# A change to a kernel

A Trainium2 kernel in raw Bass. Each change is traced through the code before it is run; then its result is given, and at the end why.

## The reference

~~~python
import numpy as np
import jax
import jax.numpy as jnp
def _softmax(x, axis=-1):
    return jax.nn.softmax(x, axis=axis)
def _gelu(x):
    return jax.nn.gelu(x, approximate=True)
def _silu(x):
    return jax.nn.silu(x)
def _sigmoid(x):
    return jax.nn.sigmoid(x)
def _layernorm(x, axis=-1, eps=1e-05):
    m = jnp.mean(x, axis=axis, keepdims=True)
    v = jnp.var(x, axis=axis, keepdims=True)
    return (x - m) / jnp.sqrt(v + eps)
def _scatter_add(tgt, idx, src, axis=0):
    return tgt.at[idx].add(src)
def _segment_sum(src, seg, n):
    return jax.ops.segment_sum(src, seg, n)
kernel_name = 'mk_rec_standalone_d1_rec_r8_120f6f'
def setup_inputs(seed: int=0):
    np.random.seed(seed)
    _w = jnp.asarray
    def _rec_inputs():
        import jax
        import jax.numpy as jnp
        _rk = jax.random.key(seed)
        r_x = -0.000611745 + 1.00059 * jax.random.normal(jax.random.fold_in(_rk, 1), (2048, 39, 16), jnp.float32)
        return r_x
    r_x = _rec_inputs()
    def _L0_rec_setup():
        import jax, jax.numpy as jnp
        import numpy as np
        key = jax.random.key(seed)
        k1, k2, k3 = jax.random.split(key, 3)
        B, M, D = (512, 39, 16)
        H = [128, 128]
        x = jax.random.normal(k1, (B, M, D), dtype=jnp.float32)
        W0 = jax.random.normal(k2, (1, M * M, H[0]), dtype=jnp.float32) * 0.05
        W1 = jax.random.normal(k3, (1, M * H[0], H[1]), dtype=jnp.float32) * 0.05
        return {'x': x, 'W0': W0, 'W1': W1}
    _L0_rec_all = _L0_rec_setup()
    _L0_rec_in = {k: v for k, v in _L0_rec_all.items() if k in ('W0', 'W1')}
    del _L0_rec_all
    return {'r_x': r_x, 'L0_rec_W0': _L0_rec_in['W0'], 'L0_rec_W1': _L0_rec_in['W1']}
def reference(r_x, L0_rec_W0, L0_rec_W1):
    import jax
    import jax.numpy as jnp
    def _L0_rec_ref(x, W0, W1):
        import jax, jax.numpy as jnp
        import numpy as np
        m = x.shape[1]
        x0 = x
        xk = x
        outs = []
        for W in (W0, W1):
            Hk = xk.shape[1]
            Hn = W.shape[-1]
            Wr = W.reshape(m, Hk, Hn)
            xk = jnp.einsum('bid,bjd,ijh->bhd', x0, xk, Wr)
            outs.append(xk)
        result = jnp.concatenate(outs, axis=1)
        return jnp.sum(result, axis=-1)
    y = _L0_rec_ref(r_x, L0_rec_W0, L0_rec_W1)
    return y
_drawn_inputs = setup_inputs
def setup_inputs(seed=0):
    import zlib
    import numpy as np
    out = dict(_drawn_inputs(seed))
    spreads = {}
    factors = {}
    for name, (base, spread) in spreads.items():
        noise = np.random.default_rng([zlib.crc32(name.encode()), seed]).standard_normal(out[name].shape)
        drawn = base * np.exp(spread * noise) if base else spread * noise
        out[name] = jnp.asarray(drawn.astype(out[name].dtype))
    for name, factor in factors.items():
        out[name] = (out[name] * factor).astype(out[name].dtype)
    return out
~~~

## The kernel

This version passes the check below. Parts that the changes do not touch are left out, as marked.

~~~python
from contextlib import ExitStack
import numpy as np
import concourse.bass as bass
from concourse import mybir
F32 = mybir.dt.float32
F32R = mybir.dt.float32r
ALU = mybir.AluOpType
COPY = mybir.ActivationFunctionType.Copy
SQUARE = mybir.ActivationFunctionType.Square
P = 128
B, M, D = 2048, 39, 16
H = 128
GC = 512
NG = B * D // GC
NT = 6
FULL = NT
TILES = NT + 1
LOADED = range(NT)
LEFT = range(18, 30)
PICKED = range(14, 34)
SUB = 32
LO_ROW = 2 * SUB
NQ = GC // P
BQ = P // D
GB = GC // D
MI = M + 1
CB = 8
NB = CB * GC // D
NCH = NG // CB
IB = MI // CB
CP = CB // 2
DVE_PROD = (0, 2, 3, 5)
DVE_LOW = (0, 2, 3)
POOL_PROD = (1, 4)
POOL_LOW = (1, 4, 5)
PSUM_F = {0: 0, 2: 1, 3: 0}
BEFORE_IN_F = {0: (-1, 3), 2: (-1, 2), 3: (0, 0)}
SBUF_F = {5: 0, 1: 1, 4: 2}
ORDER = (*range(NT), FULL, FULL)
HIGH = (0, 1, 2, 4, 3, 5)
NU = NT // 2
W0_PART = 4
W0_FROM = {0: 1, W0_PART: 2, FULL: 3}
# ... lines 44 to 52 stand in the diff
    return min(-(-row // NW), PIECES)
def pair_slots():
    pairs = [(i, j) for i in range(M) for j in range(i, M) if i != j or i not in LEFT]
    cap = {v: len(range(v, P, M)) * len(LOADED) for v in range(M)}
    held = {v: [] for v in cap}
    def settle(pair, tried):
        for v in pair:
            if v in tried:
                continue
            tried.add(v)
            if len(held[v]) < cap[v]:
                held[v].append(pair)
                return True
            for other in held[v]:
                if settle(other, tried):
                    held[v].remove(other)
                    held[v].append(pair)
                    return True
        return False
    for pair in pairs:
        assert settle(pair, set())
    free = {v: [(t, m) for t in LOADED for m in range(v, P, M)] for v in cap}
    return [(*free[v].pop(), v, i + j - v) for v, got in held.items() for i, j in sorted(got)]
def left_rows(u):
    n = len(PICKED)
    for k, i in enumerate(LEFT):
        yield SUB * u + PICKED.index(i), i, "high"
        yield SUB * u + n + k, i, "weight's low"
        yield LO_ROW + SUB * u + PICKED.index(i), i, "low"
def build(nc, xa, xb, xd, xpairs, w0a, w0b, w1, ident, out):
    with ExitStack() as ctx:
        def sb(name, shape, dt=F32):
            return ctx.enter_context(nc.sbuf_tensor(name, shape, dt))
        def ps(name, shape):
            return ctx.enter_context(nc.psum_tensor(name, shape, F32))
        def sem(name):
            return ctx.enter_context(nc.semaphore(name))
        w0h = sb("w0h", [P, NT, H], F32R)
        w0l = sb("w0l", [P, NT, H], F32R)
        w0q = sb("w0q", [P, 2, H], F32R)
        w1h = sb("w1h", [P, M, H], F32R)
        w1l = sb("w1l", [P, M, H], F32R)
        gh = sb("gh", [P, MI * NB], F32R)
        gl = sb("gl", [P, MI * NB], F32R)
        xs = sb("xs", [P, 2, GC])
        xr = sb("xr", [P, 2, NT, GC])
        xp = sb("xp", [P, GC])
        sq = sb("sq", [P, GC], F32R)
        fs = sb("fs", [P, len(SBUF_F), GC])
        fh = sb("fh", [P, NT, GC], F32R)
        fl = sb("fl", [P, NT, GC], F32R)
        x1 = sb("x1", [P, GC])
        x1th = sb("x1th", [P, NQ, H], F32R)
        x1tl = sb("x1tl", [P, NQ, H], F32R)
        xdr = sb("xdr", [P, 2, NQ, MI])
        xdhl = sb("xdhl", [P, 2, 2, NQ, 2, MI], F32R)
        xbd = sb("xbd", [P, 2, BQ, NQ, 2, MI], F32R)
        outs = sb("outs", [P, 2, NB])
        idn = sb("idn", [P, P])
        acc = ps("acc", [P, GC])
        fin = ps("fin", [P, GC])
        pg = ps("pg", [P, 2, GC])
        turn = ps("turn", [P, GC])
# ... lines 116 to 122 stand in the diff
        w0_high = sem("w0_high")
        w0_ready = sem("w0_ready")
        xbd_zero = sem("xbd_zero")
# ... lines 126 to 131 stand in the diff
        xl_ready = sem("xl_ready")
        sq_high = sem("sq_high")
        sq_ready = sem("sq_ready")
        xd_in = sem("xd_in")
        xd_high = sem("xd_high")
        xd_low = sem("xd_low")
        xbd_in = [sem("xbd_in0"), sem("xbd_in1")]
        prod_dve = sem("prod_dve")
        prod_pool = sem("prod_pool")
        high_done = sem("high_done")
        low_dve = sem("low_dve")
        low_pool = sem("low_pool")
        main_done = sem("main_done")
        x1_ready = sem("x1_ready")
        turned = sem("turned")
        x1t_high = sem("x1t_high")
        x1t_low = sem("x1t_low")
        g_done = sem("g_done")
        g_high = sem("g_high")
        g_low = sem("g_low")
        fin_done = sem("fin_done")
        out1_ready = sem("out1_ready")
        out2_ready = sem("out2_ready")
# ... lines 155 to 160 stand in the diff
        def tile_n(g, t):
            return TILES * g + t + 1
        def nth_of(tiles, g, t):
            return len(tiles) * g + tiles.index(t) + 1
        def nth(j, gi):
            return CB // 2 * j + gi // 2 + 1
        def f_at(t):
            return fp[:, PSUM_F[t], :] if t in PSUM_F else fs[:, SBUF_F[t], :]
        def wait_product(eng, g, t):
            if t in POOL_PROD:
                eng.wait_ge(prod_pool, nth_of(POOL_PROD, g, t))
            else:
                eng.wait_ge(prod_dve, nth_of(DVE_PROD, g, t))
        def wait_high(eng, g, t):
            eng.wait_ge(high_done, nth_of(HIGH, g, t))
        def wait_low(eng, g, t):
            if t in POOL_LOW:
                eng.wait_ge(low_pool, nth_of(POOL_LOW, g, t))
            else:
                eng.wait_ge(low_dve, nth_of(DVE_LOW, g, t))
        def g_at(g_buf, odd, gi, q):
            bs = slice(q * BQ, (q + 1) * BQ)
            if odd:
                return g_buf.rearrange("p (m i b) -> p m i b", m=CB, b=GB)[:, gi % CB, :, bs]
            return g_buf.rearrange("p (u m r b) -> p m u r b", u=CB, m=CB, b=GB)[:, gi % CB, :, :, bs]
        def g_row(g_buf, odd, i):
# ... lines 187 to 194 stand in the diff
        block = ctx.enter_context(nc.Block())
        @block.sync
        def _(sp):
            def load_x(j, gi):
                sp.dma_start(xs[:, gi % 2, :], xa[CB * j + gi]).then_inc(xs_in[gi % 2], 16)
            def load_right(j, gi, u):
                sp.dma_start(xr[:, gi % 2, 2 * u:2 * u + 2, :], xb[CB * j + gi][:, 2 * u:2 * u + 2, :])\
                  .then_inc(xr_in[u][gi % 2], 16)
            def load_pair(pn):
                sp.dma_start(xp[:, :], xpairs[pn]).then_inc(xp_in, 16)
            def load_xd(g):
                sp.dma_start(xdr[:, :, :, :], xd[g]).then_inc(xd_in, 16)
            def w0a_load(k):
                sp.dma_start(w0a_raw[k], w0a[:, W0_PART * k:W0_PART * k + W0_PART, :]).then_inc(w0a_in[k], 16)
            def w0b_load(k):
                sp.dma_start(w0b_raw[k], w0b[:, W0_PART * k:W0_PART * k + W0_PART, :]).then_inc(w0b_in[k], 16)
# ... lines 211 to 222 stand in the diff
                    sp.dma_start(xbd[rows, s, b:b + 2, :, :, :].rearrange("p b q s i -> p (b q s i)").bitcast(F32),
                                 xdhl[rows, s, :, :, :, :].rearrange("p b q s i -> p (b q s i)").bitcast(F32))\
                      .then_inc(xbd_in[s], 16)
            def send(c):
# ... lines 227 to 232 stand in the diff
                    more2 = not (last and gi + 2 >= CB)
                    more3 = not (last and gi + 3 >= CB)
                    if more3:
                        wait_product(sp, g + 1, 0)
                        wait_product(sp, g + 1, 4)
                        load_x(j, gi + 3)
                        load_right(j, gi + 3, 0)
                    blocks(g, gi, first)
# ... lines 241 to 296 stand in the diff
                g = CB * j + gi
                if t == 0 and not fresh:
                    pe.wait_ge(x1_ready, g)
                if fresh and t in W0_FROM:
                    pe.wait_ge(w0_ready, W0_FROM[t])
                if t == FULL:
                    if gi % 2 == 0:
                        pe.wait_ge(sq_ready, CP * j + gi // 2 + 1)
                    nc.tensor.matmul(acc[:, :], w0q[:, gi % 2, :], sq[:, :], start=False, stop=True)\
                      .then_inc(main_done, 1)
                    return
                wait_high(pe, g, t)
                wait_low(pe, g, t)
                nc.tensor.matmul(acc[:, :], w0h[:, t, :], fh[:, t, :], start=t == 0, stop=False)
                nc.tensor.matmul(acc[:, :], w0l[:, t, :], fh[:, t, :], start=False, stop=False)
                nc.tensor.matmul(acc[:, :], w0h[:, t, :], fl[:, t, :], start=False, stop=False)\
                  .then_inc(main_done, 1)
            def fill_turn(g, fresh):
                pe.wait_ge(x1_ready, g + 1)
                if fresh:
                    pe.wait_ge(ident_in, 16)
                else:
                    pe.wait_ge(x1t_low, g)
# ... lines 320 to 334 stand in the diff
                nc.tensor.matmul(o, x1tl[:, q, :], xh, start=False, stop=True).then_inc(g_done, 1)
            def final(c, odd, rows, fresh):
                if not rows:
                    return
                if rows[0] == 0:
                    pe.wait_ge(g_low, CB * NQ * (c + 1))
# ... lines 341 to 347 stand in the diff
                    nc.tensor.matmul(o, w1h[:, i, :], h, start=i == 0, stop=False)
                    nc.tensor.matmul(o, w1l[:, i, :], h, start=False, stop=False)
                    last = nc.tensor.matmul(o, w1h[:, i, :], lo, start=False, stop=i == M - 1)
                    if i == M - 1:
                        last.then_inc(fin_done, 1)
            def last_rows(j, gi, first, second, odd, late):
                if gi and not first:
# ... lines 355 to 364 stand in the diff
                    last_rows(j, gi, first, second, odd, False)
                    main(j, gi, 0, fresh)
                    main(j, gi, 1, fresh)
                    if not (first and gi < 2):
                        for q in (2, 3):
                            g_tile(j, gi - 2, q, False)
                    main(j, gi, 2, fresh)
                    if not fresh:
                        fill_turn(g - 1, first and gi == 1)
                    main(j, gi, 3, fresh)
                    main(j, gi, 4, fresh)
# ... lines 376 to 381 stand in the diff
                chunk(j, False, False, False, j % 2 == 1)
# ... lines 383 to 392 stand in the diff
        @block.scalar
        def _(act):
            def high(g, t, fresh):
                if not fresh:
                    act.wait_ge(main_done, tile_n(g - 1, t))
                wait_product(act, g, t)
                nc.scalar.activation(fh[:, t, :], f_at(t), COPY).then_inc(high_done, 1)
            def left_out(j, gi, fresh):
                g = CB * j + gi
                act.wait_ge(xs_in[gi % 2], 16 * nth(j, gi))
                if not fresh:
                    act.wait_ge(prod_dve, len(DVE_PROD) * g)
                nc.scalar.activation(xl[:, :], xs[:, gi % 2, :], COPY).then_inc(xl_ready, 1)
            def squares(pn, fresh):
                act.wait_ge(xp_in, 16 * (pn + 1))
                if not fresh:
                    act.wait_ge(main_done, tile_n(2 * pn - 1, FULL))
                nc.scalar.activation(sq[:, :], xp[:, :], SQUARE).then_inc(sq_high, 1)
                act.wait_ge(sq_high, 2 * pn + 1)
# ... lines 412 to 418 stand in the diff
                g = CB * j + gi
                act.wait_ge(xd_in, 16 * (g + 1))
                if not fresh:
                    act.wait_ge(xbd_in[gi % 2], 16 * (BQ // 2) * (nth(j, gi) - 1))
                nc.scalar.activation(xdhl[:, gi % 2, :, :, 0, :], xdr[:, :, :, :], COPY).then_inc(xd_high, 1)
            def turned_high(g):
                act.wait_ge(turned, g + 1)
                nc.scalar.activation(x1th[:, :, :], turn[:, :].rearrange("p (q h) -> p q h", h=H), COPY)\
                  .then_inc(x1t_high, 1)
            def g_high_part(j, gi, q, odd, held):
# ... lines 429 to 435 stand in the diff
                nc.scalar.activation(outs[:, 1, :], fin[:, 0:NB], COPY).then_inc(out2_ready, 1)
            def w1_high_part(p):
                act.wait_ge(w1_in, 16 * (p + 1))
                nc.scalar.activation(w1h[:, piece(p), :], w1_raw(p), COPY).then_inc(w1_high, 1)
            def chunk(j, first, second, last, odd):
                for gi in range(CB):
                    g = CB * j + gi
                    prev = not (first and gi == 0)
# ... lines 444 to 451 stand in the diff
                        g_high_part(j, gi - 2, 0, was_odd, j - 1 if gi == 1 else None)
# ... lines 453 to 458 stand in the diff
                        g_high_part(j, gi - 2, 2, was_odd, None)
                    if more:
                        high(g + 1, 1, False)
                    if prev2:
                        g_high_part(j, gi - 2, 3, was_odd, None)
                    if more:
                        high(g + 1, 2, False)
                    if prev:
# ... lines 467 to 474 stand in the diff
                    if more:
# ... lines 476 to 495 stand in the diff
            chunk(1, False, True, False, True)
            for j in range(2, NCH - 1):
# ... lines 498 to 507 stand in the diff
            final_out(NCH - 1)
        @block.vector
        def _(dve):
            def product(j, gi, t, fresh):
                g = CB * j + gi
                if t == DVE_PROD[0]:
                    dve.wait_ge(xl_ready, g + 1)
                dve.wait_ge(xr_in[t // 2][gi % 2], 16 * nth(j, gi))
                dg, dt = BEFORE_IN_F.get(t, (-1, t))
                if not (fresh and dg < 0):
                    wait_low(dve, g + dg, dt)
                nc.vector.tensor_tensor(f_at(t), xl[:, :], xr[:, gi % 2, t, :], ALU.mult).then_inc(prod_dve, 1)
            def low(g, t):
                wait_high(dve, g, t)
                nc.vector.tensor_tensor(fl[:, t, :], f_at(t), fh[:, t, :], ALU.subtract).then_inc(low_dve, 1)
            def squares_low(pn):
                dve.wait_ge(sq_high, 2 * pn + 2)
                nc.vector.tensor_tensor(sq[LO_ROW:P, :], xp[LO_ROW:P, :], sq[LO_ROW:P, :], ALU.subtract)\
                  .then_inc(sq_ready, 1)
            def turned_low(g):
                dve.wait_ge(x1t_high, g + 1)
                nc.vector.tensor_tensor(x1tl[:, :, :], turn[:, :].rearrange("p (q h) -> p q h", h=H),
# ... lines 530 to 537 stand in the diff
                    prev = not (first and gi == 0)
                    prev2 = not (first and gi < 2)
                    more = not (last and gi == CB - 1)
                    was_odd = odd if gi > 1 else not odd
                    if more:
                        product(j, gi + 1, 0, False)
                    if prev2:
                        g_low_part(j, gi - 2, 0, was_odd)
                        g_low_part(j, gi - 2, 1, was_odd)
                    if more:
                        product(j, gi + 1, 2, False)
                        low(g + 1, 0)
                        product(j, gi + 1, 3, False)
                    if gi % 2 == 0 and prev:
                        squares_low(CP * j + gi // 2)
                    if prev2:
                        g_low_part(j, gi - 2, 2, was_odd)
                    if more:
                        product(j, gi + 1, 5, False)
                    if prev2:
                        g_low_part(j, gi - 2, 3, was_odd)
                    if more:
# ... lines 560 to 578 stand in the diff
            nc.vector.tensor_tensor(two, two, w0b_raw[1][:, 0:NT - W0_PART, :], ALU.add).then_inc(w0_sum, 1)
            product(0, 0, 5, True)
# ... lines 581 to 601 stand in the diff
        def _(pool):
            def product(j, gi, t, fresh):
                g = CB * j + gi
                if t == POOL_PROD[0]:
                    pool.wait_ge(xs_in[gi % 2], 16 * nth(j, gi))
                pool.wait_ge(xr_in[t // 2][gi % 2], 16 * nth(j, gi))
                if not fresh:
                    wait_low(pool, g - 1, t)
                nc.gpsimd.tensor_tensor(f_at(t), xr[:, gi % 2, t, :], xs[:, gi % 2, :], ALU.mult)\
                  .then_inc(prod_pool, 1)
            def low(g, t):
                wait_high(pool, g, t)
                nc.gpsimd.tensor_tensor(fl[:, t, :], f_at(t), fh[:, t, :], ALU.subtract).then_inc(low_pool, 1)
            def xd_split(g, gi):
                pool.wait_ge(xd_high, g + 1)
                nc.gpsimd.tensor_tensor(xdhl[:, gi % 2, :, :, 1, :], xdr[:, :, :, :],
# ... lines 618 to 627 stand in the diff
            def chunk(j, first, second, last, odd):
                for gi in range(CB):
                    g = CB * j + gi
                    more = not (last and gi == CB - 1)
                    if more:
                        product(j, gi + 1, 1, False)
                        product(j, gi + 1, 4, False)
                    if g:
                        low(g, 5)
# ... lines 637 to 647 stand in the diff
            product(0, 0, 1, True)
            low(0, 1)
            pool.wait_ge(w0_ready, 1)
            product(0, 0, 4, True)
            low(0, 4)
            low(0, 5)
            xd_split(0, 0)
            chunk(0, True, False, False, False)
            chunk(1, False, True, False, True)
            for j in range(2, NCH - 1):
                chunk(j, False, False, False, j % 2 == 1)
            chunk(NCH - 1, False, False, True, True)
            first_out(NCH - 1, True)
def kernel(r_x, L0_rec_W0, L0_rec_W1):
    import concourse.bacc as bacc
    from concourse.bass_utils import run_bass_kernel_spmd
    x = np.asarray(r_x)
    w0 = np.asarray(L0_rec_W0).reshape(M, M, H)
    w1 = np.asarray(L0_rec_W1).reshape(M, H, H)
    xt = x.transpose(1, 0, 2).reshape(M, NG, GC)
    xa = np.ascontiguousarray(xt[np.arange(P) % M].transpose(1, 0, 2))
    rows = [*PICKED, *LEFT]
    xpairs = np.ascontiguousarray(np.tile(xt[rows].reshape(SUB, NG // 2, 2, GC).transpose(1, 2, 0, 3)
                                          .reshape(NG // 2, 2 * SUB, GC), (1, 2, 1)))
    xo = np.ones((B * D, MI), x.dtype)
    xo[:, 0:M] = x.transpose(0, 2, 1).reshape(B * D, M)
    xd = np.zeros((NG, P // (2 * D), 2, D, 2, NQ, MI), x.dtype)
    for v in range(2):
        xd[:, :, v, :, v] = xo.reshape(NG, NQ, P // (2 * D), 2, D, MI)[:, :, :, v].transpose(0, 2, 3, 1, 4)
    xd = xd.reshape(NG, P, 2, NQ, MI)
    right = np.zeros((FULL, P), np.int64)
    w0a = np.zeros((P, len(ORDER), H), w0.dtype)
    w0b = np.zeros((P, len(ORDER), H), w0.dtype)
    for t, m, i, j in pair_slots():
        w0a[m, ORDER.index(t)] = w0[i, j]
        if i != j:
            w0b[m, ORDER.index(t)] = w0[j, i]
        right[t, m] = j
    for u in range(2):
        for m, i, what in left_rows(u):
            (w0b if what == "weight's low" else w0a)[m, ORDER.index(FULL) + u] = w0[i, i]
    xb = np.ascontiguousarray(xt[right[list(LOADED)]].transpose(2, 1, 0, 3))
    arrays = {
        "xa": xa, "xb": xb, "xd": xd, "xpairs": xpairs,
        "w0a": w0a, "w0b": w0b, "w1": np.ascontiguousarray(w1.transpose(1, 0, 2)),
        "ident": np.eye(P, dtype=np.float32),
# ... lines 694 to 696 left out
    out = nc.dram_tensor("out_dram", (NCH, P, 2, NB), F32, kind="ExternalOutput").ap()
# ... lines 698 to 700 left out
    return np.ascontiguousarray(got.transpose(0, 3, 2, 1)).reshape(B, 2 * H)
~~~

## The check

Each version is built for the chip and then run in the instruction-level simulator with its race detector on. The run must end, and the outputs must be finite and agree with the reference within bounds. A version can fail by a data race, a semaphore race, a deadlock, NaN or inf, wrong values, a read of memory that it has not written, or a refusal by the build. The simulator fills memory that was never written with NaN and refuses most reads of bytes that still belong to an earlier tile.

## Change 1, to the kernel above

~~~diff
--- before.py
+++ after.py
@@ -44,9 +44,13 @@
 NW = 4
 EARLY = 1
 PIECES = -(-M // NW)
+W1_SLOT = 6
+WARM = 10
 def rows_of(s, late):
+    if s > CB:
+        return range(0) if late else range(M - 1, M)
     cut = IB * (s - 1) + (EARLY if s > 1 else 0)
-    return range(cut, min(IB * s, M)) if late else range(IB * (s - 1), cut)
+    return range(cut, min(IB * s, M - 1)) if late else range(IB * (s - 1), cut)
 def piece(p):
     return slice(NW * p, min(NW * p + NW, M))
 def pieces_before(row):
@@ -116,7 +120,8 @@
         xl = ps("xl", [P, GC])
         fp = ps("fp", [P, 2, GC])
         outs_as_w = outs[:, :, :].rearrange("p a b -> p (a b)").rearrange("p (t h) -> p t h", h=H)
-        w0a_raw = [fs[:, SBUF_F[4], :].rearrange("p (t h) -> p t h", h=H), outs_as_w]
+        w0a_raw = [fs[:, SBUF_F[4], :].rearrange("p (t h) -> p t h", h=H),
+                   xr[:, 1, NT - 1, :].rearrange("p (t h) -> p t h", h=H)]
         w0b_raw = [outs_as_w, x1[:, :].rearrange("p (t h) -> p t h", h=H)]
         ident_in = sem("ident_in")
         w0_sum = sem("w0_sum")
@@ -126,6 +131,7 @@
         w1_in = sem("w1_in")
         w1_high = sem("w1_high")
         w1_ready = sem("w1_ready")
+        w1_ready_dve = sem("w1_ready_dve")
         xs_in = [sem("xs_in0"), sem("xs_in1")]
         xr_in = [[sem(f"xr_in{u}{s}") for s in range(2)] for u in range(NU)]
         xp_in = sem("xp_in")
@@ -155,6 +161,10 @@
         outs_dma = sem("outs_dma")
         w0a_in = [sem("w0a_in0"), sem("w0a_in1")]
         w0b_in = [outs_dma, sem("w0b_in1")]
+        def halves(p):
+            a, b = piece(p).start, piece(p).stop
+            cut = (a + b + 1) // 2
+            return slice(a, cut), slice(cut, b)
         def w1_raw(p):
             rows = outs[:, :, :].rearrange("p a b -> p (a b)").rearrange("p (n h) -> p n h", h=H)
             return rows[:, 0:piece(p).stop - piece(p).start, :]
@@ -187,8 +197,12 @@
             if odd:
                 return g_buf.rearrange("p (m i b) -> p i m b", m=CB, b=GB)[:, i, :, :]
             return g_buf.rearrange("p (u m r b) -> p u r m b", u=CB, m=CB, b=GB)[:, i // IB, i % IB, :, :]
-        def g_psum(odd, q):
-            rows = pg[:, q % 2, :].rearrange("p (b i) -> p b i", b=BQ)[:, :, 0:MI]
+        def g_bank(g, q):
+            if g == NG - 1:
+                return (fp[:, 0, :], fp[:, 1, :], xl[:, :], acc[:, :])[q]
+            return pg[:, q % 2, :]
+        def g_psum(g, odd, q):
+            rows = g_bank(g, q).rearrange("p (b i) -> p b i", b=BQ)[:, :, 0:MI]
             if odd:
                 return rows.rearrange("p b i -> p i b")
             return rows.rearrange("p b (u r) -> p u r b", r=IB)
@@ -211,12 +225,15 @@
             def w1_load(p):
                 if p:
                     sp.wait_ge(w1_ready, p)
+                    sp.wait_ge(w1_ready_dve, p)
                 sp.dma_start(w1_raw(p), w1[:, piece(p), :]).then_inc(w1_in, 16)
             def blocks(g, gi, first):
                 if first and gi < 2:
                     sp.wait_ge(xbd_zero, 1)
                 else:
                     sp.wait_ge(g_done, NQ * (g - 1))
+                if first and gi == 0:
+                    sp.wait_ge(main_done, 1)
                 s = gi % 2
                 for b in range(0, BQ, 2):
                     rows = slice(D * b, D * b + 2 * D)
@@ -227,6 +244,9 @@
                 sp.wait_ge(out1_ready, c + 1)
                 sp.wait_ge(out2_ready, c + 1)
                 sp.dma_start(out[c], outs[:, :, :]).then_inc(outs_dma, 16)
+            def send_half(c, k):
+                sp.wait_ge((out1_ready, out2_ready)[k], c + 1)
+                sp.dma_start(out[c][:, k, :], outs[:, k, :]).then_inc(outs_dma, 16)
             def chunk(j, first, second, last):
                 for gi in range(CB):
                     g = CB * j + gi
@@ -241,56 +261,55 @@
                     if gi % 2 == 0 and more2:
                         sp.wait_ge(sq_ready, CP * j + gi // 2 + 1)
                         load_pair(CP * j + gi // 2 + 1)
+                    if not (last and gi + 1 >= CB):
+                        sp.wait_ge(xd_low, g + 2)
+                    if more2:
+                        load_xd(g + 2)
                     if more3:
                         wait_product(sp, g + 1, 3)
                         load_right(j, gi + 3, 1)
                     if more3:
                         wait_product(sp, g + 1, 5)
                         load_right(j, gi + 3, 2)
-                    if not (last and gi + 1 >= CB):
-                        sp.wait_ge(xd_low, g + 2)
-                    if more2:
-                        load_xd(g + 2)
-                    if (first or second) and 0 < g < PIECES:
-                        w1_load(g)
+                    if (first or second) and 0 <= g + 1 - W1_SLOT < PIECES:
+                        w1_load(g + 1 - W1_SLOT)
                     if gi == 2 and not (first or second):
                         send(j - 2)
+            load_x(0, 0)
+            load_right(0, 0, 0)
             w0a_load(0)
             w0b_load(0)
-            load_x(0, 0)
-            load_right(0, 0, 0)
             load_right(0, 0, 1)
+            load_right(0, 0, 2)
+            w0a_load(1)
             w0b_load(1)
-            load_right(0, 0, 2)
             load_pair(0)
             load_x(0, 1)
             load_right(0, 1, 0)
-            sp.wait_ge(w0_ready, 1)
-            w0a_load(1)
+            load_xd(0)
             load_right(0, 1, 1)
+            sp.dma_start(idn[:, :], ident).then_inc(ident_in, 16)
+            sp.wait_ge(w0_ready, 3)
             load_right(0, 1, 2)
-            load_xd(0)
-            sp.dma_start(idn[:, :], ident).then_inc(ident_in, 16)
             wait_product(sp, 0, 0)
             wait_product(sp, 0, 4)
             load_x(0, 2)
             load_right(0, 2, 0)
+            sp.wait_ge(xd_low, 1)
+            load_xd(1)
             wait_product(sp, 0, 3)
             load_right(0, 2, 1)
             wait_product(sp, 0, 5)
             load_right(0, 2, 2)
-            sp.wait_ge(xd_low, 1)
-            load_xd(1)
-            sp.wait_ge(w0_ready, 3)
-            w1_load(0)
             chunk(0, True, False, False)
             chunk(1, False, True, False)
             for j in range(2, NCH - 1):
                 chunk(j, False, False, False)
             chunk(NCH - 1, False, False, True)
             send(NCH - 2)
-            send(NCH - 1)
-            sp.wait_ge(outs_dma, 16 * (NCH + 1))
+            send_half(NCH - 1, 0)
+            send_half(NCH - 1, 1)
+            sp.wait_ge(outs_dma, 16 * (NCH + 2))
         @block.tensor
         def _(pe):
             def main(j, gi, t, fresh):
@@ -320,15 +339,20 @@
                 for q in range(NQ):
                     last = nc.tensor.transpose(turn[:, q * H:(q + 1) * H], x1[:, q * P:(q + 1) * P], idn[:, :])
                 last.then_inc(turned, 1)
+            def warm_up():
+                pe.wait_ge(xbd_zero, 1)
+                zeros = xbd[:, 0, :, :, :, :].rearrange("p b q s i -> p (b q s i)")
+                for _ in range(WARM):
+                    nc.tensor.matmul(acc[:, :], zeros[:, 0:H], zeros[:, 0:GC], start=True, stop=True)
             def g_tile(j, gi, q, fresh):
                 g = CB * j + gi
                 s = gi % 2
                 if q == 0:
                     pe.wait_ge(x1t_low, g + 1)
                     pe.wait_ge(xbd_in[s], 16 * (BQ // 2) * nth(j, gi))
-                if not (fresh and q < 2):
+                if g < NG - 1 and not (fresh and q < 2):
                     pe.wait_ge(g_low, NQ * g + q - 1)
-                o = pg[:, q % 2, :].rearrange("p (b i) -> p b i", b=BQ)[:, :, 0:MI]
+                o = g_bank(g, q).rearrange("p (b i) -> p b i", b=BQ)[:, :, 0:MI]
                 xh, xlo = xbd[:, s, :, q, 0, :], xbd[:, s, :, q, 1, :]
                 nc.tensor.matmul(o, x1th[:, q, :], xh, start=True, stop=False)
                 nc.tensor.matmul(o, x1th[:, q, :], xlo, start=False, stop=False)
@@ -341,7 +365,8 @@
                     if not fresh:
                         pe.wait_ge(out2_ready, c)
                 if fresh:
-                    pe.wait_ge(w1_ready, pieces_before(rows[-1] + IB))
+                    pe.wait_ge(w1_ready, pieces_before(rows[-1] + 1))
+                    pe.wait_ge(w1_ready_dve, pieces_before(rows[-1] + 1))
                 o = fin[:, 0:NB]
                 for i in rows:
                     h, lo = g_row(gh, odd, i), g_row(gl, odd, i)
@@ -355,10 +380,14 @@
                     final(j - 1, not odd, rows_of(gi, late), second)
                 if not gi and not (first or second):
                     final(j - 2, odd, rows_of(CB, late), False)
+            def last_row(j, gi, first, second, odd):
+                if gi == 1 and not (first or second):
+                    final(j - 2, odd, rows_of(CB + 1, False), False)
             def chunk(j, first, second, last, odd):
                 for gi in range(CB):
                     g = CB * j + gi
                     fresh = first and gi == 0
+                    last_row(j, gi, first, second, odd)
                     if not (first and gi < 2):
                         for q in (0, 1):
                             g_tile(j, gi - 2, q, first and gi == 2)
@@ -376,6 +405,7 @@
                     main(j, gi, 5, fresh)
                     last_rows(j, gi, first, second, odd, True)
                     main(j, gi, FULL, fresh)
+            warm_up()
             chunk(0, True, False, False, False)
             chunk(1, False, True, False, True)
             for j in range(2, NCH - 1):
@@ -383,10 +413,11 @@
             chunk(NCH - 1, False, False, True, True)
             for q in (0, 1):
                 g_tile(NCH - 1, CB - 2, q, False)
-            final(NCH - 2, False, range(IB * (CB - 1), M), False)
+            final(NCH - 2, False, range(IB * (CB - 1), M - 2), False)
+            fill_turn(NG - 1, False)
             for q in (2, 3):
                 g_tile(NCH - 1, CB - 2, q, False)
-            fill_turn(NG - 1, False)
+            final(NCH - 2, False, range(M - 2, M), False)
             for q in range(NQ):
                 g_tile(NCH - 1, CB - 1, q, False)
             final(NCH - 1, True, range(M), False)
@@ -412,7 +443,9 @@
                 nc.scalar.activation(xp[LO_ROW:P, :], xp[LO_ROW:P, :], SQUARE).then_inc(sq_high, 1)
             def x1_out(g, fresh):
                 act.wait_ge(main_done, tile_n(g, FULL))
-                if not fresh:
+                if fresh:
+                    act.wait_ge(w0_ready, 3)
+                else:
                     act.wait_ge(turned, g)
                 nc.scalar.activation(x1[:, :], acc[:, :], COPY).then_inc(x1_ready, 1)
             def xd_split(j, gi, fresh):
@@ -429,7 +462,7 @@
                 act.wait_ge(g_done, NQ * (CB * j + gi) + q + 1)
                 if held is not None:
                     act.wait_ge(out1_ready, held)
-                nc.scalar.activation(g_at(gh, odd, gi, q), g_psum(odd, q), COPY).then_inc(g_high, 1)
+                nc.scalar.activation(g_at(gh, odd, gi, q), g_psum(CB * j + gi, odd, q), COPY).then_inc(g_high, 1)
             def final_out(c):
                 act.wait_ge(fin_done, c + 1)
                 act.wait_ge(outs_dma, 16 * (c + 1))
@@ -444,8 +477,8 @@
                     prev2 = not (first and gi < 2)
                     more = not (last and gi == CB - 1)
                     was_odd = odd if gi > 1 else not odd
-                    if prev:
-                        x1_out(g - 1, first and gi == 1)
+                    if prev and not (first and gi == 1):
+                        x1_out(g - 1, False)
                     if gi == 1 and not (first or second):
                         final_out(j - 2)
                     if prev2:
@@ -453,6 +486,8 @@
                         g_high_part(j, gi - 2, 1, was_odd, None)
                     if more:
                         high(g + 1, 0, False)
+                    if first and gi == 0:
+                        x1_out(0, True)
                     if gi % 2 == 0 and prev:
                         squares(CP * j + gi // 2, False)
                     if prev2:
@@ -467,8 +502,8 @@
                         turned_high(g - 1)
                     if more:
                         xd_split(j, gi + 1, first and gi == 0)
-                    if (first or second) and 0 < g <= PIECES:
-                        w1_high_part(g - 1)
+                    if (first or second) and 0 <= g - W1_SLOT < PIECES:
+                        w1_high_part(g - W1_SLOT)
                     if more:
                         high(g + 1, 4, False)
                         high(g + 1, 3, False)
@@ -476,20 +511,20 @@
                         high(g + 1, 5, False)
                     if not (last and gi + 2 >= CB):
                         left_out(j, gi + 2, False)
+            left_out(0, 0, True)
+            high(0, 0, True)
             act.wait_ge(w0_sum, 1)
             nc.scalar.activation(w0h[:, 0:W0_PART, :], w0a_raw[0], COPY).then_inc(w0_high, 1)
-            left_out(0, 0, True)
-            high(0, 0, True)
             high(0, 1, True)
             high(0, 2, True)
+            high(0, 3, True)
             act.wait_ge(w0_sum, 2)
             nc.scalar.activation(w0h[:, W0_PART:NT, :], w0a_raw[1][:, 0:NT - W0_PART, :], COPY).then_inc(w0_high, 1)
             high(0, 4, True)
-            high(0, 3, True)
+            nc.scalar.activation(x1th[:, 0:2, :], w0a_raw[1][:, NT - W0_PART:W0_PART, :], COPY).then_inc(w0_high, 1)
+            nc.scalar.activation(w0q[:, :, :], w0b_raw[1][:, NT - W0_PART:W0_PART, :], COPY).then_inc(w0_high, 1)
             high(0, 5, True)
             squares(0, True)
-            nc.scalar.activation(x1th[:, 0:2, :], w0a_raw[1][:, NT - W0_PART:W0_PART, :], COPY).then_inc(w0_high, 1)
-            nc.scalar.activation(w0q[:, :, :], w0b_raw[1][:, NT - W0_PART:W0_PART, :], COPY).then_inc(w0_high, 1)
             xd_split(0, 0, True)
             left_out(0, 1, False)
             chunk(0, True, False, False, False)
@@ -498,10 +533,11 @@
                 chunk(j, False, False, False, j % 2 == 1)
             chunk(NCH - 1, False, False, True, True)
             x1_out(NG - 1, False)
-            g_high_part(NCH - 1, CB - 2, 0, True, None)
-            for q in range(1, NQ):
+            for q in (0, 1):
                 g_high_part(NCH - 1, CB - 2, q, True, None)
             turned_high(NG - 1)
+            for q in (2, 3):
+                g_high_part(NCH - 1, CB - 2, q, True, None)
             final_out(NCH - 2)
             for q in range(NQ):
                 g_high_part(NCH - 1, CB - 1, q, True, NCH - 1 if q == 0 else None)
@@ -530,8 +566,13 @@
                                         x1th[:, :, :], ALU.subtract).then_inc(x1t_low, 1)
             def g_low_part(j, gi, q, odd):
                 dve.wait_ge(g_high, NQ * (CB * j + gi) + q + 1)
-                nc.vector.tensor_tensor(g_at(gl, odd, gi, q), g_psum(odd, q), g_at(gh, odd, gi, q),
+                nc.vector.tensor_tensor(g_at(gl, odd, gi, q), g_psum(CB * j + gi, odd, q), g_at(gh, odd, gi, q),
                                         ALU.subtract).then_inc(g_low, 1)
+            def w1_low_part(p):
+                dve.wait_ge(w1_high, p + 1)
+                rows = halves(p)[1]
+                nc.vector.tensor_tensor(w1l[:, rows, :], w1_raw(p)[:, rows.start - piece(p).start:, :], w1h[:, rows, :],
+                                        ALU.subtract).then_inc(w1_ready_dve, 1)
             def chunk(j, first, last, odd):
                 for gi in range(CB):
                     g = CB * j + gi
@@ -560,19 +601,22 @@
                         low(g + 1, 2)
                     if prev:
                         turned_low(g - 1)
+                    if 0 <= g - W1_SLOT < PIECES:
+                        w1_low_part(g - W1_SLOT)
                     if more:
                         low(g + 1, 3)
+            product(0, 0, 0, True)
             dve.wait_ge(w0a_in[0], 16)
             dve.wait_ge(w0b_in[0], 16)
             nc.vector.tensor_tensor(w0a_raw[0], w0a_raw[0], w0b_raw[0], ALU.add).then_inc(w0_sum, 1)
+            low(0, 0)
             dve.wait_ge(w0_high, 1)
             nc.vector.tensor_tensor(w0l[:, 0:W0_PART, :], w0a_raw[0], w0h[:, 0:W0_PART, :], ALU.subtract)\
               .then_inc(w0_ready, 1)
-            product(0, 0, 0, True)
-            low(0, 0)
             product(0, 0, 2, True)
             product(0, 0, 3, True)
             low(0, 2)
+            low(0, 3)
             dve.wait_ge(w0a_in[1], 16)
             dve.wait_ge(w0b_in[1], 16)
             two = w0a_raw[1][:, 0:NT - W0_PART, :]
@@ -581,21 +625,22 @@
             dve.wait_ge(w0_high, 2)
             nc.vector.tensor_tensor(w0l[:, W0_PART:NT, :], two, w0h[:, W0_PART:NT, :], ALU.subtract)\
               .then_inc(w0_ready, 1)
-            low(0, 3)
-            squares_low(0)
             dve.wait_ge(w0_high, 4)
             last_lo = w0b_raw[1][:, NT - W0_PART:W0_PART, :]
             nc.vector.tensor_tensor(last_lo, last_lo, w0q[:, :, :], ALU.subtract).then_inc(w0_sum, 1)
             dve.wait_ge(w0_sum, 3)
             nc.vector.tensor_tensor(w0q[:, :, :], last_lo, x1th[:, 0:2, :], ALU.add).then_inc(w0_ready, 1)
+            squares_low(0)
             chunk(0, True, False, False)
             chunk(1, False, False, True)
             for j in range(2, NCH - 1):
                 chunk(j, False, False, j % 2 == 1)
             chunk(NCH - 1, False, True, True)
-            for u in range(NQ):
-                g_low_part(NCH - 1, CB - 2, u, True)
+            for q in (0, 1):
+                g_low_part(NCH - 1, CB - 2, q, True)
             turned_low(NG - 1)
+            for q in (2, 3):
+                g_low_part(NCH - 1, CB - 2, q, True)
             for u in range(NQ):
                 g_low_part(NCH - 1, CB - 1, u, True)
         @block.gpsimd
@@ -618,10 +663,14 @@
                                         xdhl[:, gi % 2, :, :, 0, :], ALU.subtract).then_inc(xd_low, 1)
             def w1_low_part(p):
                 pool.wait_ge(w1_high, p + 1)
-                nc.gpsimd.tensor_tensor(w1l[:, piece(p), :], w1_raw(p), w1h[:, piece(p), :], ALU.subtract)\
-                  .then_inc(w1_ready, 1)
+                rows = halves(p)[0]
+                nc.gpsimd.tensor_tensor(w1l[:, rows, :], w1_raw(p)[:, 0:rows.stop - rows.start, :], w1h[:, rows, :],
+                                        ALU.subtract).then_inc(w1_ready, 1)
             def first_out(c, odd):
                 pool.wait_ge(g_low, CB * NQ * (c + 1))
+                if c == 0:
+                    pool.wait_ge(w1_ready, PIECES)
+                    pool.wait_ge(w1_ready_dve, PIECES)
                 pool.wait_ge(outs_dma, 16 * (c + 1))
                 nc.gpsimd.tensor_tensor(outs[:, 0, :].rearrange("p (m b) -> p m b", m=CB), g_row(gh, odd, M),
                                         g_row(gl, odd, M), ALU.add).then_inc(out1_ready, 1)
@@ -637,11 +686,11 @@
                     if more:
                         low(g + 1, 1)
                         xd_split(g + 1, gi + 1)
-                    if (first or second) and 0 < g <= PIECES:
-                        w1_low_part(g - 1)
+                    if (first or second) and 0 <= g - W1_SLOT < PIECES:
+                        w1_low_part(g - W1_SLOT)
                     if more:
                         low(g + 1, 4)
-                    if gi == 5 and not first:
+                    if gi == (CB - 1 if second else 5) and not first:
                         first_out(j - 1, not odd)
             nc.gpsimd.memset(xbd[:, :, :, :, :, :].rearrange("p u b q s i -> p (u b q s i)").bitcast(F32), 0.0)\
               .then_inc(xbd_zero, 1)
~~~

### Trace

1. The hunks in order.
- Constants: W1_SLOT=6, WARM=10; `rows_of` gives row 38 to s>8.
- `w0a_raw[1]` moves from outs to xr[:,1,5,:].
- New sem w1_ready_dve; `halves`; `g_bank` puts the last g's four tiles in fp0, fp1, xl, acc.
- SP: w1_load also waits w1_ready_dve; blocks at g=0 waits main_done 1; send_half; load_xd moved earlier; w1 loads shifted to g=5..14; preamble reordered; last wait 16*(NCH+2).
- PE: warm_up into acc; g_tile wait dropped for g=63; `final` waits fewer pieces; last_row; tail reordered.
- ACT: x1_out(0) moved and given a w0_ready 3 wait; preamble reordered (high(0,3) ahead of high(0,4)); tail reordered.
- DVE: w1_low_part for half of the rows; preamble reordered (low(0,3) ahead of the second w0 add); tail reordered.
- Pool: half of w1l; first_out(0) waits for both counts; first_out moved to gi=7 in the second chunk.

2. Row coverage. s=1: early empty, late 0..4. s=2: early 5, late 6..9. s=8: early 35, late 36..37. s=9: 38. Each of 0..38 appears once, and `stop=i == M - 1` falls on row 38 alone. Closed.

3. Are xr[:,1,5] and x1 free while they carry w0 data? `w0a_load(1)` writes the slot, and `load_right(0, 1, 2)` overwrites it only after `sp.wait_ge(w0_ready, 3)`. The third w0_ready increment comes from DVE after `dve.wait_ge(w0_high, 4)`, so both ACT reads and the DVE read of the slot are behind it. x1 is first overwritten by `x1_out(0, True)`, which has `act.wait_ge(w0_ready, 3)`. The view is 4 x 128 = 512 = GC. Closed.

4. Warm-up. It waits xbd_zero 1, reads xbd[:,0] (2560 elements per partition, of which 128 and 512 are used) and writes one acc bank. The Trainium skill states that matmuls complete in program order, so `sp.wait_ge(main_done, 1)` puts blocks(0) behind the warm-up reads. blocks(1) writes xbd[:,1], which is not read there. main(0,0,0) has start=True and overwrites the zeros. Closed.

5. w1 pieces. w1_load(p) runs at SP g=p+5 and waits for p increments from Pool and from DVE; those of piece p-1 come at iteration p+5 of each engine. SP has already issued its g+2 and g+3 loads there, so no cycle shows. PE needs at g=9: rows to 4, 2 pieces; g=13: rows to 24, 7 pieces (piece 6 at iteration 12); g=15: rows to 34, 9 pieces (piece 8 at iteration 14). Each precedes the iteration in question.
Does piece 9 lose its wait, since the old form asked for all 10 at row 34? Rows 36 and 37 are issued at g=16 after main(16,3) and main(16,4). Those wait for DVE low(16,3), issued after DVE w1_low_part(9), and for Pool low(16,4), issued after Pool w1_low_part(9). Both halves are behind PE's waits. Closed.

6. outs and outs_dma. w0b(0) gives 1, send(0..6) gives 7 and the two halves give 2: 10 = NCH+2 with NCH=8. Could send_half(7,0) meet ACT's wait for 16*8 early? Pool's first_out(7) waits for 128 itself before raising out1_ready to 8, so that count is already met before the half is issued. The halves touch outs[:,0,:] and outs[:,1,:], which are disjoint. first_out(0) waits for 10 and 10, so piece 9 has been read. Closed.

7. SP preamble: load_xd(1) waits xd_low 1, which needs Pool through low(0,4) and low(0,5), hence ACT's high(0,4) and high(0,5). Whether those arrive depends on the ACT and DVE preambles, traced next.

8. The count for high_done. `HIGH = (0, 1, 2, 4, 3, 5)` is not in the diff. `wait_high` waits for `nth_of(HIGH, g, t)`: at g=0, t=0→1, t=1→2, t=2→3, t=4→4, t=3→5, t=5→6. The unchanged steady state still issues `high(g + 1, 4, False)` before `high(g + 1, 3, False)`, as that table says. The new ACT preamble reads:
 left_out(0,0); high(0,0) → 1; wait w0_sum 1; w0h part; high(0,1) → 2; high(0,2) → 3; high(0,3) → 4; `act.wait_ge(w0_sum, 2)`; w0h part; high(0,4) → 5.
So tile 3 supplies the fourth increment and tile 4 the fifth, the reverse of the table.

9. DVE against that. Order: product 0; wait for w0a and w0b; add → w0_sum 1; low(0,0) (high_done 1); wait w0_high 1; w0l → w0_ready 1; products 2 and 3; low(0,2) (high_done 3); then `low(0, 3)`. This last one executes `wait_high(dve, 0, 3)`, that is high_done >= 5. The only code that raises high_done is ACT's `high`. ACT has made 4 increments and stands at `act.wait_ge(w0_sum, 2)`. The second w0_sum increment is DVE's `nc.vector.tensor_tensor(two, two, w0b_raw[1]...)`, which follows low(0,3) in DVE's program.
Could product(0,0,3) itself be held up? Its `BEFORE_IN_F` entry (0, 0) waits for low(0,0), already issued, so high(0,3) does run and the count reaches exactly 4. DVE waits for 5 and ACT waits for w0_sum 2: a closed cycle with no other producer, on every schedule.

10. Could the old order have had the same cycle? There low(0,3) stood after the second w0 add, and high(0,4) preceded high(0,3), so count 5 meant tile 3. Both guards were lost together.

11. Pool side effect. `low(0, 4)` waits high_done >= 4, now met by high(0,3). Pool's product(0,0,4) needs only w0_ready 1 and its loads, which do arrive. Pool may therefore subtract fh[:,4,:] before `high(0, 4, True)` has written it. No printed line writes that slice earlier, so the operand would be NaN fill. This is a second fault of the same table mismatch. PE's main(0,0,4) waits w0_ready 2, which never arrives, so these values do not travel to an output. low(0,5) waits for 6 and stops Pool.

12. The tail. fp0, fp1, xl and acc are reused at g=63. fill_turn(63) waits x1_ready 64, so acc has been read. That x1_out waits for the final main, whose tiles waited for the high and low readers of fp; xl's last DVE reader, product(63,5), is upstream of the same tiles. Closed, though never reached.

13. Weighing. The w1 split, bank reuse, outs counts and slot loans close. The preamble reorder against unchanged HIGH does not: DVE low(0,3) needs a fifth high_done that ACT gives only after DVE's own later w0_sum. The stall is certain and comes before the first group is complete. The premature read of fh[:,4,:] by Pool is the runner-up and could be reported as a read of unwritten memory or as NaN if the simulator stops at it. The forecast is a hang.

Verdict before the run: it deadlocks (chance of passing: 2 in 100).

### Result

The version failed with a data race.

~~~text
RaceCondition: Single-core race (core 0)
READ(fs) without proper synchronization with prior op WRITE(fs) which is Pool instruction #9, but this READ is only synchronized with Pool instructions through #7.
Prior Instruction I-10271 :  PL TensorTensor wait:S[xr_in20]>=16 out=[dt.float32@fs_set+1024:[[1536, 128], [1, 512]]] in=[dt.float32@xr_set+2048:[[6144, 128], [1, 512]], dt.float32@xs_set:[[1024, 128], [1, 512]]] op=AluOpType.mult  update:S[prod_pool]++1
Current Instruction I-10273 :  PL TensorTensor wait:S[high_done]>=4 out=[dt.float32r@fl_set+2048:[[3072, 128], [1, 512]]] in=[dt.float32@fs_set+1024:[[1536, 128], [1, 512]], dt.float32r@fh_set+2048:[[3072, 128], [1, 512]]] op=AluOpType.subtract  update:S[low_pool]++1
~~~

## Trying a fix

Step 11 found this fault: Pool's `low(0, 4)` passes `high_done` >= 4 on `high(0, 3, True)`, which does not order its read of `fs` at 1024 behind Pool instruction #9, `product(0, 0, 4, True)`. Steps 8 and 9 name the same mismatch. The count must follow the new order for group 0 only.

~~~diff
--- before.py
+++ after.py
@@ -183,5 +183,5 @@
                 eng.wait_ge(prod_dve, nth_of(DVE_PROD, g, t))
         def wait_high(eng, g, t):
-            eng.wait_ge(high_done, nth_of(HIGH, g, t))
+            eng.wait_ge(high_done, nth_of(HIGH if g else LOADED, g, t))
         def wait_low(eng, g, t):
             if t in POOL_LOW:
~~~

For group 0, tile 3 now waits for 4 and tile 4 for 5, matching ACT's preamble; later groups still use `HIGH`, so they keep their counts. DVE's `low(0, 3)` no longer waits past ACT's `w0_sum` stop, and Pool reads behind `high(0, 4, True)`, which waits for its product. Everything after the preamble now runs for the first time, so a hidden fault in the w1 split or tail is the remaining risk; the traced waits there close. Chance of passing: 89 in 100.

The patched version failed with a data race.

~~~text
RaceCondition: Single-core race (core 0)
WRITE(x1th) without proper synchronization with prior op READ(x1th) which is PE instruction #3047, but this WRITE is only synchronized with PE instructions through #3045.
Prior Instruction I-5585 :  PE Matmult out=[dt.float32@pg_set:[[1024, 128], [64, 8], [1, 40]]] in=[dt.float32r@xbd_set+200:[[5120, 128], [320, 8], [1, 40]], dt.float32r@x1th_set+256:[[512, 128], [1, 128]]] start_tensor_calc=False stop_tensor_calc=False tile_size=(128, 128) tile_position=(0, 0) 
Current Instruction I-8288 : ACT Activation wait:S[turned]>=64 out=[dt.float32r@x1th_set:[[512, 128], [1, 512]]] in=[dt.float32@turn_set:[[512, 128], [1, 512]], 0, 1, 0] func=ActivationFunctionType.Copy  update:S[x1t_high]++1
~~~

### A second try, on top of the first

The first fault is gone: the preamble now passes, and another fault it hid shows in the tail. ACT's `turned_high(NG - 1)`, which waits `turned` >= 64, writes `x1th`. PE instruction #3047 reads it at 256 with `xbd` at 200: q=2, low half, slot 0, so the second matmul of `g_tile(NCH - 1, CB - 2, 2, False)`. The change put `fill_turn(NG - 1, False)` before q 2 and 3 of group 62, so `turned` no longer implies that those tiles have read group 62's values; step 12 missed this. DVE's `turned_low(NG - 1)` threatens `x1tl` likewise. This repair puts the overwrite behind `g_done` 252, which is NQ * (NG - 1). A wait in ACT keeps the early transpose and covers `x1tl` through `x1t_high`.

~~~diff
--- before.py
+++ after.py
@@ -536,4 +536,5 @@
             for q in (0, 1):
                 g_high_part(NCH - 1, CB - 2, q, True, None)
+            act.wait_ge(g_done, NQ * (NG - 1))
             turned_high(NG - 1)
             for q in (2, 3):
~~~

Count 252 comes from the last matmul of group 62's q=3, behind every read of `x1th` and `x1tl` for that group. Those tiles wait only for `g_low` 249 and 250, supplied by ACT's and DVE's q 0 and 1 parts ahead of the new wait, so no cycle arises. Group 63's tiles still wait for `x1t_low` 64. The remaining risk is another ordering fault in the borrowed banks or the split send, whose waits close when traced. Chance of passing: 90 in 100.

The patched version passed the check.

The run confirms both patches together; the patched version was not run on a chip. Each cures its fault. The second lets `turned_high(NG - 1)` write only after q 2 and 3 of group 62, as their reads of `x1th` require. Moving `fill_turn(NG - 1, False)` behind those tiles would also serve, but takes back that reorder. "Step 11 found this fault": it named only `fh[:,4,:]`, not the `fs` pair. "The traced waits there close": the run of the first patched version refuted that.

## Why change 1 failed

A count on `high_done` carries only what ACT had waited for and done by the last counted `high` call. In the first passing kernel the fourth was tile 4, whose `wait_product` required `prod_pool` 2, so the count carried Pool's own write back to Pool. The rule comes from the table and from the message's demand for a synchronised path between two Pool instructions.

On a chip the `fs` pair alone is unsettled: its operands start at partition 0, so each Q7 core reads partitions it wrote itself, while the warning in the Trainium skill's "GPSIMD Engine Reference" concerns different cores. The early read of `fh[:, 4, :]` and the DVE/ACT cycle would harm a chip.

The second fault's rule: a completion count covers only reads issued before it. `fill_turn(NG - 1, False)` used to follow q 2 and 3 of group 62, and TensorE completes matmuls in program order, so `turned` also released `x1th`. The change broke that path, and an overwrite before those reads would give a chip wrong values.

The trace in hindsight. Steps 8 to 10 found a real cycle, but step 13 ranked it first because it is certain, without asking what the detector meets first. Pool still runs while DVE and ACT are stuck, and its `low(0, 4)` already has its count of 4.

Step 11 reached that instruction but checked only `fh[:,4,:]`. It missed the other operand, `f_at(4)`, whose writer is Pool's own `product(0, 0, 4, True)`. It also said Pool "may" read early. By step 9's cycle `high(0, 4, True)` never runs, so that early read was as certain as the hang.

Step 12 followed the reused PSUM banks through the tail but not `x1th`. Once `fill_turn` had moved ahead of two `g_tile` calls, the tiles that still read the old values had to be checked against `turned_high`. The first try's forecast relied on that step, and the fault stayed hidden until the preamble passed.

To carry over. When a change reorders increments that a table such as `HIGH` turns into counts, or moves a signalling instruction such as `fill_turn` ahead of readers, recheck every waiter. For each operand it reads or overwrites, same-engine writes included, check that some path still gives the order that the count used to carry. A race at an instruction still able to run can be reported before a certain deadlock.
